# A change to a kernel

A Trainium2 kernel in raw Bass. Each change is traced through the code before it is run; then its result is given, and at the end why.

## The inputs

From the reference program:

~~~python
kernel_name = 'mk_adj_resnorm_d1_adj_r2_3b1262'
_drawn_inputs = setup_inputs
def setup_inputs(seed: int=0):
    np.random.seed(seed)
    _w = jnp.asarray
    def _rec_inputs():
        import jax
        import jax.numpy as jnp
        _gk = jax.random.key(seed)
        x = -0.0002928 + 1 * jax.random.normal(jax.random.fold_in(_gk, 1), (16, 512, 256), jnp.float32)
        _w = (1.0 + jnp.arange(512, dtype=jnp.float32)) ** (-0.5)
        _w = _w / _w.mean()
        _pij = jnp.clip(0.015625 * _w[:, None] * _w[None, :], 0.0, 1.0)
        _a = jax.random.uniform(jax.random.fold_in(_gk, 2), (16, 512, 512)) < _pij
        _a = jnp.logical_or(_a, jnp.swapaxes(_a, -1, -2))
        _a = jnp.logical_or(_a, jnp.eye(512, dtype=bool))
        _af = _a.astype(jnp.float32)
        _af = _af * jax.random.uniform(jax.random.fold_in(_gk, 3), (16, 512, 512), jnp.float32, 0.05, 1)
        adj = _af
        return (x, adj)
    x, adj = _rec_inputs()
    def _L0_gnn_setup():
        import jax, jax.numpy as jnp
        import numpy as np
        B, N, DIN, DOUT, K = (4, 1024, 256, 256, 3)
        key = jax.random.key(seed)
        ks = jax.random.split(key, 8)
        X = jax.random.normal(ks[0], (B, N, DIN), dtype=jnp.float32)
        A = jax.random.uniform(ks[1], (B, N, N), dtype=jnp.float32)
        Wv = jax.random.normal(ks[2], (DIN, DOUT), dtype=jnp.float32) * 0.02
        bv = jax.random.normal(ks[3], (DOUT,), dtype=jnp.float32) * 0.02
        aw = jax.random.normal(ks[4], (2 * DOUT, 1), dtype=jnp.float32) * 0.05
        ab = jax.random.normal(ks[5], (1,), dtype=jnp.float32) * 0.05
        Wk = jax.random.normal(ks[6], (K, DIN, DOUT), dtype=jnp.float32) * 0.02
        bk = jax.random.normal(ks[7], (K, DOUT), dtype=jnp.float32) * 0.02
        return {'X': X, 'A': A, 'Wv': Wv, 'bv': bv, 'aw': aw, 'ab': ab, 'Wk': Wk, 'bk': bk}
    _L0_gnn_all = _L0_gnn_setup()
    _L0_gnn_in = {k: v for k, v in _L0_gnn_all.items() if k in ('Wv', 'bv', 'aw', 'ab', 'Wk', 'bk')}
    del _L0_gnn_all
    return {'x': x, 'adj': adj, 'L0_gnn_Wv': _L0_gnn_in['Wv'], 'L0_gnn_bv': _L0_gnn_in['bv'], 'L0_gnn_aw': _L0_gnn_in['aw'], 'L0_gnn_ab': _L0_gnn_in['ab'], 'L0_gnn_Wk': _L0_gnn_in['Wk'], 'L0_gnn_bk': _L0_gnn_in['bk']}
def setup_inputs(seed=0):
    import zlib
    import numpy as np
    out = dict(_drawn_inputs(seed))
    spreads = {}
    factors = {'L0_gnn_Wv': 4.355, 'L0_gnn_bv': 23.591, 'L0_gnn_aw': 4.428}
    for name, (base, spread) in spreads.items():
        noise = np.random.default_rng([zlib.crc32(name.encode()), seed]).standard_normal(out[name].shape)
        drawn = base * np.exp(spread * noise) if base else spread * noise
        out[name] = jnp.asarray(drawn.astype(out[name].dtype))
    for name, factor in factors.items():
        out[name] = (out[name] * factor).astype(out[name].dtype)
    return out
~~~

## The kernel

This version passes the check below. Parts that the changes do not touch are left out, as marked.

~~~python
from contextlib import ExitStack
import concourse.bass as bass
from concourse import mybir
ALU = mybir.AluOpType
ACT = mybir.ActivationFunctionType
F32 = mybir.dt.float32
F32R = mybir.dt.float32r
P = 128
ROWSUM_EPS = 1e-12
LN_EPS = 1e-5
PAR = 2
WARM_UP = 4, 5
def build(nc, xT, adjT, x, WvT, a_bv, ab, Wk, bk, out):
    G, N, D = x.shape
    NB = N // P
    KB = D // P
    STEPS = Wk.shape[0]
    assert NB == 4 and KB == 2 and STEPS == 3 and G % 2 == 0
    WA = 2 * D
    WB = D + 2
    SJ, SI = D, D + 1
    U1 = D + 2
    PAIR = NB // 2
    HALF = N // 2
    xT_of = xT.rearrange("(q u) p k n -> q u p k n", u=PAR)
    adjT_of = adjT.rearrange("(q u) p b n -> q u p b n", u=PAR)
    x_of = x.rearrange("(q u) (p b) d -> q u p (b d)", u=PAR, b=NB)
    out_of = out.rearrange("(q u) (p b) d -> q u p (b d)", u=PAR, b=NB)
    def done(g4, n):
        return g4 + n
    with ExitStack() as ctx:
        def sb(name, shape, dt=F32):
            return ctx.enter_context(nc.sbuf_tensor(name, shape, dt))
        def ps(name, shape):
            return ctx.enter_context(nc.psum_tensor(name, shape, F32))
        def sem(name):
            return ctx.enter_context(nc.semaphore(name))
# ... lines 38 to 40 left out
        wvT = sb("wvT", [P, KB, D])
        a_bv_sb = sb("a_bv_sb", [P, KB, 3])
        bk_ab = sb("bk_ab", [STEPS, D + 2])
        ones = sb("ones", [P, P])
        bias_row = sb("bias_row", [P, WB])
# ... lines 46 to 51 left out
        g0s = [sb(f"g0s{u}", [P, NB, WB]) for u in range(PAR)]
        g1 = [sb(f"g1_{u}", [P, NB, D]) for u in range(PAR)]
        factors = [sb(f"factors{u}", [P, NB, 2]) for u in range(PAR)]
        g2_hi = [sb(f"g2_hi{u}", [P, NB, U1], F32R) for u in range(PAR)]
        g2_lo = [sb(f"g2_lo{u}", [P, NB, D], F32R) for u in range(PAR)]
        alpha = sb("alpha", [P, NB, N])
        al_hi = [sb(f"al_hi{u}", [P, NB, N], F32R) for u in range(PAR)]
# ... lines 59 to 73 left out
        shift = sb("shift", [P, NB])
        res = [sb(f"res{u}", [P, NB, D]) for u in range(PAR)]
        ps_a = ps("ps_a", [P, 2, WA])
        ps_b = ps("ps_b", [P, 512])
        ps_z = ps("ps_z", [P, N])
        ps_u = ps("ps_u", [P, NB, 512])
        w_loaded = sem("w_loaded")
        w12_loaded = sem("w12_loaded")
# ... lines 82 to 92 left out
        setup = sem("setup")
# ... lines 94 to 100 left out
        g2_ready = sem("g2_ready")
        g0s_ready = sem("g0s_ready")
        z_done = sem("z_done")
        factors_done = sem("factors_done")
        ones_ready = sem("ones_ready")
        exp_done = sem("exp_done")
        alpha_done = sem("alpha_done")
        alh_ready = sem("alh_ready")
        al_ready = sem("al_ready")
# ... lines 110 to 127 left out
        LOOPED = 4 * (G - 2)
        @block.sync
        def _(sp):
            def load_xT(q, u, first=False):
                if not first:
                    sp.wait_ge(x_split, done(8 * q + 4 * u, -4))
                sp.dma_start(xT_in[u][:, :, :], xT_of[q, u]).then_inc(xT_loaded[u], 16)
            def load_adj(q, u, first=False):
                if not first:
                    sp.wait_ge(alpha_done, done(8 * q + 4 * u, -4))
                sp.dma_start(adj_in[u][:, :, :], adjT_of[q, u]).then_inc(adj_loaded[u], 16)
            def load_x(q, u, first=False):
                if not first:
                    sp.wait_ge(y_done, done(8 * q + 4 * u, -4))
                sp.dma_start(x_in[u][:, :, :].rearrange("p b d -> p (b d)"), x_of[q, u]).then_inc(x_loaded[u], 16)
            sp.dma_start(wvT[:, :, :], WvT).then_inc(v_loaded, 16)
            sp.dma_start(w_raw[:, :, WA:WA + D], Wk[0].rearrange("(k p) n -> p k n", p=P)).then_inc(w_loaded, 16)
            sp.dma_start(bk_ab[:, 0:D], bk).then_inc(rows_loaded, 16)
            sp.wait_ge(zeroed, 1)
            sp.dma_start(bk_ab[0:1, D:D + 1], ab.rearrange("(o n) -> o n", o=1)).then_inc(rows_loaded, 16)
            for k in range(1, STEPS):
                sp.dma_start(w_raw[:, :, (k - 1) * D:k * D], Wk[k].rearrange("(k p) n -> p k n", p=P))\
                    .then_inc(w12_loaded, 16)
            load_xT(0, 1, first=True)
            load_adj(0, 0, first=True)
            load_adj(0, 1, first=True)
            for u in range(PAR):
                load_xT(1, u)
                load_adj(1, u)
                load_x(0, u, first=True)
            with sp.Fori(2, G // PAR, 1) as q:
                for u in range(PAR):
                    load_xT(q, u)
                    load_adj(q, u)
                    load_x(q - 1, u)
            for u in range(PAR):
                load_x(G // PAR - 1, u)
            results = [r[:, :, :].rearrange("p b d -> p (b d)") for r in res]
            sp.wait_ge(res_ready, 4 * G - 4)
            sp.dma_start(out_of[G // PAR - 1, 0], results[0]).then_inc(last_stored, 16)
            sp.wait_ge(res_ready, 4 * G - 2)
            sp.dma_start(out_of[G // PAR - 1, 1][:, 0:PAIR * D], results[1][:, 0:PAIR * D]).then_inc(last_stored, 16)
            sp.wait_ge(res_ready, 4 * G - 1)
            sp.wait_ge(last_block, 1)
            sp.dma_start(out_of[G // PAR - 1, 1][:, PAIR * D:], results[1][:, PAIR * D:]).then_inc(last_stored, 16)
            sp.wait_ge(stored[0], 8 * G - 16)
            sp.wait_ge(stored[1], 8 * G - 16)
            sp.wait_ge(last_stored, 48)
        @block.gpsimd
        def _(pool):
            nc.gpsimd.memset(bk_ab[:, D:D + 2], 0.0).then_inc(zeroed, 1)
            nc.gpsimd.memset(ident[:, :], 0.0).then_inc(zeroed, 1)
            nc.gpsimd.memset(ones[:, :], 1.0)
# ... lines 181 to 194 left out
            def mean(g4, half):
                rows = slice(2 * half, 2 * half + 2)
                pool.wait_ge(y_done, done(g4, 2 * half + 2))
                if half == 0 and (not isinstance(g4, int) or g4 > 0):
                    pool.wait_ge(norm_ready, g4)
                nc.gpsimd.tensor_scalar(minus_mean[:, rows], y_sum[:, rows], -1.0 / D, None, ALU.mult)\
                    .then_inc(mean_done, 2)
# ... lines 202 to 216 left out
            def both(g4):
                mean(g4, 0)
                mean(g4, 1)
                norm(g4, 0)
                norm(g4, 1)
# ... lines 222 to 227 left out
        def _(pe):
            def products_a(g4, u, blocks):
                for b in blocks:
                    if b >= 2 or not isinstance(g4, int) or g4 >= 4:
                        pe.wait_ge(g2_ready, done(g4, b - 1))
                    rows = slice(b * P, (b + 1) * P)
                    for k in range(KB):
                        bank = ps_a[:, b % 2, :]
                        nc.tensor.matmul(bank, xT_hi[u][:, k, rows], w_hi[:, k, 0:WA], start=k == 0, stop=False)
                        nc.tensor.matmul(bank, xT_hi[u][:, k, rows], w_lo[:, k, 0:WA], start=False, stop=False)
                        end = nc.tensor.matmul(bank, xT_lo[u][:, k, rows], w_hi[:, k, 0:WA], start=False,
                                               stop=k == KB - 1)
                    end.then_inc(wa_done, 1)
            def products_b(g4, u, b, start=False):
                if isinstance(g4, int) and g4 == 0 and b % 2 == 0:
                    pe.wait_ge(x_split, done(g4, b + 2))
                elif b == 0:
                    pe.wait_ge(x_split, done(g4, 4))
                if not start:
                    pe.wait_ge(g0s_ready, done(g4, b))
                elif g4 > 0:
                    pe.wait_ge(g0s_ready, done(g4, b - 3))
                rows = slice(b * P, (b + 1) * P)
                bank = ps_u[:, b, 0:WB] if start else ps_b[:, 0:WB]
                for k in range(KB):
                    cols = slice(WA, WA + WB)
                    nc.tensor.matmul(bank, xT_hi[u][:, k, rows], w_hi[:, k, cols], start=k == 0, stop=False)
                    nc.tensor.matmul(bank, xT_hi[u][:, k, rows], w_lo[:, k, cols], start=False, stop=False)
                    end = nc.tensor.matmul(bank, xT_lo[u][:, k, rows], w_hi[:, k, cols], start=False,
                                           stop=k == KB - 1)
                end.then_inc(wb_done, 1)
            def spread_si(g4, u):
                pe.wait_ge(g0s_ready, done(g4, 4))
                if not isinstance(g4, int) or g4 > 0:
                    pe.wait_ge(exp_done, g4)
                for b in range(NB):
                    end = nc.tensor.transpose(ps_z[:, b * P:(b + 1) * P],
                                              g0s[u][:, b, SI:SI + 1].to_broadcast([P, P]), ident[:, :])
                end.then_inc(z_done, 4)
            def apply_1(g4, u, b, after_first=False, sources=range(NB)):
                if sources[0] == 0:
                    if after_first:
                        pe.wait_ge(v_done, done(g4, b - 3))
                    elif not isinstance(g4, int) or g4 > 0:
                        pe.wait_ge(h_done, done(g4, b - 3))
                    else:
                        pe.wait_ge(g0s_ready, done(4, b + 1))
                cols = slice(b * P, (b + 1) * P)
                for j in sources:
                    if b == 0 and j % 2 == 0:
                        pe.wait_ge(al_ready, done(g4, j + 2))
                        pe.wait_ge(g2_ready, done(g4, j + 2))
                    nc.tensor.matmul(ps_u[:, b, 0:U1], al_hi[u][:, j, cols], g2_hi[u][:, j, :], start=j == 0,
                                     stop=False)
                    nc.tensor.matmul(ps_u[:, b, 0:D], al_hi[u][:, j, cols], g2_lo[u][:, j, :], start=False,
                                     stop=False)
                    end = nc.tensor.matmul(ps_u[:, b, 0:U1], al_lo[u][:, j, cols], g2_hi[u][:, j, :], start=False,
                                           stop=j == NB - 1)
                if NB - 1 in sources:
                    end.then_inc(t1_done, 1)
            def apply_2(g4, u, b, sources=range(NB), bank=None):
                pe.wait_ge(v_ready, done(g4, max(sources) + 1))
                bank = ps_u[:, b, 0:D] if bank is None else bank
                cols = slice(b * P, (b + 1) * P)
                for j in sources:
                    nc.tensor.matmul(bank, al_hi[u][:, j, cols], v_hi[u][:, j, :], start=j == 0, stop=False)
                    nc.tensor.matmul(bank, al_hi[u][:, j, cols], v_lo[u][:, j, :], start=False, stop=False)
                    end = nc.tensor.matmul(bank, al_lo[u][:, j, cols], v_hi[u][:, j, :], start=False,
                                           stop=j == NB - 1)
                if NB - 1 in sources:
                    end.then_inc(t2_done, 1)
            ALL = range(NB)
            def warm_up(products):
                for _ in range(products):
                    nc.tensor.matmul(ps_a[:, 0, 0:P], ident[:, :], ident[:, :], start=True, stop=True)
            pe.wait_ge(ident_ready, 1)
            warm_up(WARM_UP[0])
            pe.wait_ge(v_loaded, 32)
            for k in range(KB):
                for e in range(KB):
                    end = nc.tensor.matmul(ps_z[:, 2 * k:2 * k + 2], wvT[:, e, k * P:(k + 1) * P], a_bv_sb[:, e, 0:2],
                                           start=e == 0, stop=e == KB - 1)
            end.then_inc(score_done, 1)
            warm_up(WARM_UP[1])
            pe.wait_ge(w_ready, 1)
            products_b(0, 0, 0, start=True)
            products_b(0, 0, 1, start=True)
            pe.wait_ge(rows_loaded, 32)
            nc.tensor.matmul(ps_b[:, 0:D + 2], ones[0:STEPS, :], bk_ab[:, :], start=True, stop=False)
            for e in range(KB):
                end = nc.tensor.matmul(ps_b[:, D:D + 2], a_bv_sb[:, e, 2:3].to_broadcast([P, P]), a_bv_sb[:, e, 0:2],
                                       start=False, stop=e == KB - 1)
            end.then_inc(bias_done, 1)
            products_b(0, 0, 2, start=True)
            products_b(0, 0, 3, start=True)
            pe.wait_ge(w_ready, 2)
            products_a(0, 0, [0])
            spread_si(0, 0)
            products_a(0, 0, ALL[1:3])
            products_b(4, 1, 0, start=True)
            products_b(4, 1, 1, start=True)
            products_a(0, 0, ALL[3:])
            products_b(4, 1, 2, start=True)
            products_b(4, 1, 3, start=True)
            pe.wait_ge(ones_ready, 2)
            for b in ALL:
                apply_1(0, 0, b, sources=ALL[:2])
            spread_si(4, 1)
            products_a(4, 1, [0])
            for b in ALL:
                apply_1(0, 0, b, sources=ALL[2:])
            with pe.Fori(0, LOOPED, 8) as pair4:
                for u in range(PAR):
                    g4 = pair4 + 4 * u
                    products_a(g4 + 4, 1 - u, ALL[1:3])
                    products_b(g4 + 8, u, 0)
                    products_a(g4 + 4, 1 - u, ALL[3:])
                    apply_2(g4, u, 0)
                    apply_2(g4, u, 1)
                    apply_2(g4, u, 2)
                    products_b(g4 + 8, u, 1)
                    apply_2(g4, u, 3)
                    products_b(g4 + 8, u, 2)
                    apply_1(g4 + 4, 1 - u, 0)
                    products_b(g4 + 8, u, 3)
                    apply_1(g4 + 4, 1 - u, 1)
                    spread_si(g4 + 8, u)
                    apply_1(g4 + 4, 1 - u, 2)
                    products_a(g4 + 8, u, [0])
                    apply_1(g4 + 4, 1 - u, 3)
# ... lines 358 to 360 left out
            for b in ALL:
                apply_1(LOOPED + 4, 1, b, after_first=b == 3)
            pe.wait_ge(g0s_ready, 4 * G)
            apply_2(LOOPED, 0, 3, bank=ps_b[:, 0:D])
            for sources in (ALL[:2], ALL[2:]):
                for b in ALL:
                    if sources[0] == 0:
                        pe.wait_ge(v_done, done(LOOPED + 4, b + 1))
                    apply_2(LOOPED + 4, 1, b, sources)
        @block.scalar
        def _(act):
            def split_x(g4, u, loads):
                act.wait_ge(xT_loaded[u], loads)
                if not isinstance(g4, int) or g4 >= 8:
                    act.wait_ge(wa_done, done(g4, -4))
                nc.scalar.activation(xT_hi[u][:, :, :], xT_in[u][:, :, :], ACT.Copy).then_inc(xh_ready, 4)
            def leave_a(g4, u, b):
                act.wait_ge(wa_done, done(g4, b + 1))
                if b == 0 and (not isinstance(g4, int) or g4 >= 8):
                    act.wait_ge(t1_done, done(g4, -4))
                    act.wait_ge(v_done, done(g4, -4))
                nc.scalar.activation(g2_hi[u][:, b, 0:D], ps_a[:, b % 2, D:WA], ACT.Copy)
                nc.scalar.activation(g1[u][:, b, :], ps_a[:, b % 2, 0:D], ACT.Copy).then_inc(g1_ready, 1)
            def factor(g4, u):
                act.wait_ge(g0s_ready, done(g4, 4))
                if not isinstance(g4, int) or g4 >= 8:
                    act.wait_ge(denom_done, done(g4, -4))
                nc.scalar.activation(factors[u][:, :, :], g0s[u][:, :, D:WB], ACT.Exp, scale=0.2)\
                    .then_inc(factors_done, 4)
            def exponential(g4, u, b):
                if b == 0:
                    act.wait_ge(z_done, done(g4, 4))
                    if not isinstance(g4, int) or g4 > 0:
                        act.wait_ge(al_ready, g4)
                nc.scalar.activation(alpha[:, b, :], ps_z[:, :], ACT.Exp, scale=-0.8, bias=g0s[u][:, b, SJ:SJ + 1])\
                    .then_inc(exp_done, 1)
            def alpha_high(g4, u, half):
                act.wait_ge(alpha_done, done(g4, 2 * half + 2))
                if half == 0 and (not isinstance(g4, int) or g4 >= 8):
                    act.wait_ge(t2_done, done(g4, -4))
                rows = slice(2 * half, 2 * half + 2)
                nc.scalar.activation(al_hi[u][:, rows, :], alpha[:, rows, :], ACT.Copy).then_inc(alh_ready, 2)
            def v_high(g4, u, half):
                act.wait_ge(v_done, done(g4, 2 * half + 2))
                if half == 0 and (not isinstance(g4, int) or g4 >= 8):
                    act.wait_ge(t2_done, done(g4, -4))
                rows = slice(2 * half, 2 * half + 2)
                nc.scalar.activation(v_hi[u][:, rows, :], v[u][:, rows, :], ACT.Copy).then_inc(vh_ready, 2)
            def deviation(g4, u, b, stores=0):
                act.wait_ge(mean_done, done(g4, b + 1))
                if b == 0 and (not isinstance(g4, int) or g4 >= 8):
                    act.wait_ge(stored[u], stores)
                nc.scalar.activation(res[u][:, b, :], y[u][:, b, :], ACT.Square, bias=minus_mean[:, b:b + 1],
                                     accum_out=dev_sum[:, b:b + 1]).then_inc(dev_done, 1)
            def deviations(g4, u, half, stores=0):
                deviation(g4, u, 2 * half, stores)
                deviation(g4, u, 2 * half + 1)
            def normalise(g4, u, half, blocks=2):
                act.wait_ge(norm_ready, done(g4, 2 * half + 2))
                for b in range(2 * half, 2 * half + blocks):
                    nc.scalar.activation(res[u][:, b, :], y[u][:, b, :], ACT.Identity, bias=shift[:, b:b + 1],
                                         scale=rstd[:, b:b + 1]).then_inc(res_ready, 1)
            def store(q, g4, u):
                act.wait_ge(res_ready, done(g4, 4))
                act.dma_start(out_of[q, u], res[u][:, :, :].rearrange("p b d -> p (b d)")).then_inc(stored[u], 16)
# ... lines 426 to 436 left out
            nc.scalar.activation(xT_hi[0][:, :, HALF:N], xT_in[0][:, :, HALF:N], ACT.Copy).then_inc(xh_ready, 2)
            act.wait_ge(w12_loaded, 32)
            nc.scalar.activation(w_hi[:, :, 0:WA], w_raw[:, :, 0:WA], ACT.Copy).then_inc(w_hi_ready, 1)
            split_x(4, 1, 16)
# ... lines 441 to 455 left out
            def finish(q, g4, u):
                normalise(g4, u, 0)
                normalise(g4, u, 1)
                store(q, g4, u)
            def step(q, g4, u, first=False, prepare=True, split=True, xT_loads=0, stores=0):
                leave_a(g4 + 4, 1 - u, 0)
                v_high(g4, u, 0)
                leave_a(g4 + 4, 1 - u, 1)
                v_high(g4, u, 1)
                leave_a(g4 + 4, 1 - u, 2)
                leave_a(g4 + 4, 1 - u, 3)
                alpha_high(g4 + 4, 1 - u, 0)
                alpha_high(g4 + 4, 1 - u, 1)
                if not first:
                    deviations(g4 - 4, 1 - u, 1)
                    finish(q, g4 - 4, 1 - u)
                if prepare:
                    factor(g4 + 8, u)
                if split:
                    split_x(g4 + 12, 1 - u, xT_loads)
                if prepare:
                    for b in range(NB):
                        exponential(g4 + 8, u, b)
                deviations(g4, u, 0, stores)
            LAST = G // PAR - 1
            step(0, 0, 0, first=True, xT_loads=32)
            step(0, 4, 1, xT_loads=48)
# ... lines 483 to 488 left out
            v_high(LOOPED, 0, 0)
            leave_a(LOOPED + 4, 1, 1)
            v_high(LOOPED, 0, 1)
            leave_a(LOOPED + 4, 1, 2)
            alpha_high(LOOPED + 4, 1, 0)
            leave_a(LOOPED + 4, 1, 3)
            alpha_high(LOOPED + 4, 1, 1)
            deviations(LOOPED - 4, 1, 1)
            finish(LAST - 1, LOOPED - 4, 1)
            v_high(LOOPED + 4, 1, 0)
            deviations(LOOPED, 0, 0, 16 * LAST)
# ... lines 500 to 508 left out
        def _(dve):
            def split_x(g4, u):
                dve.wait_ge(x_split, g4)
                dve.wait_ge(xh_ready, done(g4, 4))
                nc.vector.tensor_tensor(xT_lo[u][:, :, :], xT_in[u][:, :, :], xT_hi[u][:, :, :].bitcast(F32),
                                        ALU.subtract).then_inc(x_split, 4)
            def leave_b(g4, u, b, start=False):
                dve.wait_ge(wb_done, done(g4, b + 1))
                if not isinstance(g4, int) or g4 >= 8:
                    dve.wait_ge(h_done, done(g4, b - 7))
                bank = ps_u[:, b, 0:WB] if start else ps_b[:, 0:WB]
                nc.vector.tensor_tensor(g0s[u][:, b, :], bank, bias_row[:, :], ALU.add)\
                    .then_inc(g0s_ready, 1)
            def g2_low(g4, u, b):
                dve.wait_ge(g1_ready, done(g4, b + 1))
                nc.vector.tensor_tensor(g2_lo[u][:, b, :], ps_a[:, b % 2, D:WA], g2_hi[u][:, b, 0:D].bitcast(F32),
                                        ALU.subtract).then_inc(g2_ready, 1)
            def times_adj(g4, u, half, loads=0):
                dve.wait_ge(exp_done, done(g4, 2 * half + 2))
                if half == 0:
                    dve.wait_ge(factors_done, done(g4, 4))
                    dve.wait_ge(adj_loaded[u], loads)
                for b in (2 * half, 2 * half + 1):
                    nc.vector.scalar_tensor_tensor(alpha[:, b, :], alpha[:, b, :], factors[u][:, b, 0:1],
                                                   adj_in[u][:, b, :], ALU.max, ALU.mult).then_inc(alpha_done, 1)
            def alpha_low(g4, u, half):
                dve.wait_ge(alh_ready, done(g4, 2 * half + 2))
                rows = slice(2 * half, 2 * half + 2)
                nc.vector.tensor_tensor(al_lo[u][:, rows, :], alpha[:, rows, :], al_hi[u][:, rows, :].bitcast(F32),
                                        ALU.subtract).then_inc(al_ready, 2)
            def row_sums(g4, u, half):
                rows = slice(2 * half, 2 * half + 2)
                dve.wait_ge(t1_done, done(g4, 2 * half + 2))
                nc.vector.scalar_tensor_tensor(denom[:, rows], factors[u][:, rows, 1], ROWSUM_EPS, ps_u[:, rows, D],
                                               ALU.mult, ALU.add).then_inc(denom_done, 2)
            def invert(g4, u, half):
                rows = slice(2 * half, 2 * half + 2)
                dve.wait_ge(denom_done, done(g4, 2 * half + 2))
                nc.vector.reciprocal(rcp[u][:, rows], denom[:, rows]).then_inc(rcp_done, 2)
            def combine(g4, u, half):
                dve.wait_ge(rcp_done, done(g4, 2 * half + 2))
                for b in range(2 * half, 2 * half + 2):
                    nc.vector.scalar_tensor_tensor(v[u][:, b, :], ps_u[:, b, 0:D], rcp[u][:, b:b + 1], g1[u][:, b, :],
                                                   ALU.mult, ALU.add).then_inc(v_done, 1)
            def v_low(g4, u, half):
                dve.wait_ge(vh_ready, done(g4, 2 * half + 2))
                rows = slice(2 * half, 2 * half + 2)
                nc.vector.tensor_tensor(v_lo[u][:, rows, :], v[u][:, rows, :], v_hi[u][:, rows, :].bitcast(F32),
                                        ALU.subtract).then_inc(v_ready, 2)
            def hidden(g4, u, b, bank=None):
                dve.wait_ge(t2_done, done(g4, b + 1))
                bank = ps_u[:, b, 0:D] if bank is None else bank
                nc.vector.scalar_tensor_tensor(h[:, b, :], bank, rcp[u][:, b:b + 1], g0s[u][:, b, 0:D],
                                               ALU.mult, ALU.add).then_inc(h_done, 1)
            def residual(g4, u, b, loads):
                dve.wait_ge(h_done, done(g4, b + 1))
                if b == 0:
                    dve.wait_ge(x_loaded[u], loads)
                    if not isinstance(g4, int) or g4 > 0:
                        dve.wait_ge(mean_done, g4)
                    if not isinstance(g4, int) or g4 >= 8:
                        dve.wait_ge(res_ready, done(g4, -4))
                nc.vector.scalar_tensor_tensor(y[u][:, b, :], h[:, b, :], 0.0, x_in[u][:, b, :], ALU.max, ALU.add,
                                               accum_out=y_sum[:, b:b + 1]).then_inc(y_done, 1)
            dve.wait_ge(score_done, 1)
            for a, scale in enumerate((1.0, -1.0)):
                nc.vector.tensor_scalar(w_raw[:, :, WA + D + a],
                                        ps_z[:, 0:2 * KB].rearrange("p (k a) -> p k a", a=2)[:, :, a], scale, None,
                                        ALU.mult).then_inc(setup, 1)
            def first_split(half):
                nodes = slice(half * HALF, (half + 1) * HALF)
                dve.wait_ge(xh_ready, 2 * half + 2)
                nc.vector.tensor_tensor(xT_lo[0][:, :, nodes], xT_in[0][:, :, nodes],
                                        xT_hi[0][:, :, nodes].bitcast(F32), ALU.subtract).then_inc(x_split, 2)
# ... lines 583 to 588 left out
            nc.vector.tensor_tensor(w_lo[:, :, 0:WA], w_raw[:, :, 0:WA], w_hi[:, :, 0:WA].bitcast(F32), ALU.subtract)\
                .then_inc(w_ready, 1)
            dve.wait_ge(bias_done, 1)
            nc.vector.tensor_copy(bias_row[:, 0:WB], ps_b[:, 0:WB]).then_inc(setup, 1)
            dve.wait_ge(setup, 3)
            nc.vector.tensor_tensor(bias_row[:, SJ:SJ + 1], bias_row[:, SJ:SJ + 1], bias_row[:, SI:SI + 1], ALU.add)\
                .then_inc(setup, 1)
            dve.wait_ge(setup, 4)
            nc.vector.memset(bias_row[:, SI:SI + 1], 0.0).then_inc(setup, 1)
            dve.wait_ge(setup, 5)
            leave_b(0, 0, 0, start=True)
            leave_b(0, 0, 1, start=True)
# ... lines 601 to 615 left out
            row_sums(0, 0, 0)
            invert(0, 0, 0)
            combine(0, 0, 0)
            def step(g4, u, prepare=True, split=True, x_loads=0, adj_loads=0):
                g2_low(g4 + 4, 1 - u, 0)
                row_sums(g4, u, 1)
                invert(g4, u, 1)
                combine(g4, u, 1)
                g2_low(g4 + 4, 1 - u, 1)
                v_low(g4, u, 0)
                v_low(g4, u, 1)
                g2_low(g4 + 4, 1 - u, 2)
                times_adj(g4 + 4, 1 - u, 1)
                g2_low(g4 + 4, 1 - u, 3)
                hidden(g4, u, 0)
                if prepare:
                    leave_b(g4 + 8, u, 0)
                alpha_low(g4 + 4, 1 - u, 0)
                hidden(g4, u, 1)
                if prepare:
                    leave_b(g4 + 8, u, 1)
                alpha_low(g4 + 4, 1 - u, 1)
                hidden(g4, u, 2)
                residual(g4, u, 0, x_loads)
                hidden(g4, u, 3)
                if prepare:
                    leave_b(g4 + 8, u, 2)
                residual(g4, u, 1, x_loads)
                residual(g4, u, 2, x_loads)
                if prepare:
                    leave_b(g4 + 8, u, 3)
                residual(g4, u, 3, x_loads)
                if split:
                    split_x(g4 + 12, 1 - u)
                if prepare:
                    times_adj(g4 + 8, u, 0, adj_loads)
                row_sums(g4 + 4, 1 - u, 0)
                invert(g4 + 4, 1 - u, 0)
                combine(g4 + 4, 1 - u, 0)
            step(0, 0, x_loads=16, adj_loads=32)
            step(4, 1, x_loads=16, adj_loads=32)
            with dve.Fori(8, LOOPED - 8, 8) as pair4:
                for u in range(PAR):
                    step(pair4 + 4 * u, u, x_loads=2 * pair4 + 16, adj_loads=2 * pair4 + 32)
            step(LOOPED - 8, 0, x_loads=8 * G - 16, adj_loads=8 * G)
            step(LOOPED - 4, 1, split=False, x_loads=8 * G - 16, adj_loads=8 * G)
            g2_low(LOOPED + 4, 1, 0)
            row_sums(LOOPED, 0, 1)
            invert(LOOPED, 0, 1)
            combine(LOOPED, 0, 1)
            g2_low(LOOPED + 4, 1, 1)
            v_low(LOOPED, 0, 0)
            v_low(LOOPED, 0, 1)
            g2_low(LOOPED + 4, 1, 2)
            times_adj(LOOPED + 4, 1, 1)
            alpha_low(LOOPED + 4, 1, 0)
            g2_low(LOOPED + 4, 1, 3)
# ... lines 673 to 683 left out
            row_sums(LOOPED + 4, 1, 1)
            invert(LOOPED + 4, 1, 1)
            combine(LOOPED + 4, 1, 1)
            hidden(LOOPED, 0, 3, bank=ps_b[:, 0:D])
            residual(LOOPED, 0, 3, 8 * G)
            v_low(LOOPED + 4, 1, 1)
            def last_mean(b):
                dve.wait_ge(y_done, done(LOOPED + 4, b + 1))
                if b == 0:
                    dve.wait_ge(norm_ready, LOOPED + 4)
                nc.vector.tensor_scalar(minus_mean[:, b:b + 1], y_sum[:, b:b + 1], -1.0 / D, None, ALU.mult)\
                    .then_inc(mean_done, 1)
# ... lines 696 to 710 left out
def kernel(x, adj, L0_gnn_Wv, L0_gnn_bv, L0_gnn_aw, L0_gnn_ab, L0_gnn_Wk, L0_gnn_bk):
# ... lines 712 to 715 left out
    G, N, D = x.shape
    NB, KB = N // P, D // P
    xT = np.ascontiguousarray(x.reshape(G, P, NB, KB, P).transpose(0, 4, 3, 2, 1)).reshape(G, P, KB, N)
    adjT = np.ascontiguousarray(adj.reshape(G, P, NB, P, NB).transpose(0, 3, 4, 2, 1)).reshape(G, P, NB, N)
    WvT = np.asarray(L0_gnn_Wv).T.reshape(KB, P, D).transpose(1, 0, 2)
    aw, bv = np.asarray(L0_gnn_aw).reshape(2, KB, P), np.asarray(L0_gnn_bv).reshape(1, KB, P)
    a_bv = np.concatenate([aw, bv]).transpose(2, 1, 0)
# ... lines 723 to 726 left out
    ins = [nc.dram_tensor(f"{k}_dram", a.shape, mybir.dt.from_np(a.dtype), kind="ExternalInput").ap()
           for k, a in arrays.items()]
    out = nc.dram_tensor("out_dram", x.shape, F32, kind="ExternalOutput").ap()
    build(nc, *ins, out)
    r = run_bass_kernel_spmd(nc, [{f"{k}_dram": a for k, a in arrays.items()}], core_ids=[0])
    return r.results[0]["out_dram"]
~~~

## The check

Each version is built for the chip and then run in the instruction-level simulator with its race detector on. The run must end, and the outputs must be finite and agree with the reference within bounds. A version can fail by a data race, a semaphore race, a deadlock, NaN or inf, wrong values, a read of memory that it has not written, or a refusal by the build. The simulator fills memory that was never written with NaN and refuses most reads of bytes that still belong to an earlier tile.

## Change 1, to the kernel above

~~~diff
--- before.py
+++ after.py
@@ -10,7 +10,8 @@
 LN_EPS = 1e-5
 PAR = 2
 WARM_UP = 4, 5
-def build(nc, xT, adjT, x, WvT, a_bv, ab, Wk, bk, out):
+SQUARE = 32
+def build(nc, xT, adjT, x, WvT, a_bv, ab, Wk, bk, si_row, out):
     G, N, D = x.shape
     NB = N // P
     KB = D // P
@@ -25,6 +26,7 @@
     xT_of = xT.rearrange("(q u) p k n -> q u p k n", u=PAR)
     adjT_of = adjT.rearrange("(q u) p b n -> q u p b n", u=PAR)
     x_of = x.rearrange("(q u) (p b) d -> q u p (b d)", u=PAR, b=NB)
+    row_of = si_row.rearrange("o (b q f) -> q (o b) f", b=NB, f=SQUARE)
     out_of = out.rearrange("(q u) (p b) d -> q u p (b d)", u=PAR, b=NB)
     def done(g4, n):
         return g4 + n
@@ -52,6 +54,8 @@
         g0s = [sb(f"g0s{u}", [P, NB, WB]) for u in range(PAR)]
         g1 = [sb(f"g1_{u}", [P, NB, D]) for u in range(PAR)]
         factors = [sb(f"factors{u}", [P, NB, 2]) for u in range(PAR)]
+        si_turn = sb("si_turn", [P, SQUARE])
+        si_wide = sb("si_wide", [P, N])
         g2_hi = [sb(f"g2_hi{u}", [P, NB, U1], F32R) for u in range(PAR)]
         g2_lo = [sb(f"g2_lo{u}", [P, NB, D], F32R) for u in range(PAR)]
         alpha = sb("alpha", [P, NB, N])
@@ -74,8 +78,7 @@
         shift = sb("shift", [P, NB])
         res = [sb(f"res{u}", [P, NB, D]) for u in range(PAR)]
         ps_a = ps("ps_a", [P, 2, WA])
-        ps_b = ps("ps_b", [P, 512])
-        ps_z = ps("ps_z", [P, N])
+        ps_b = ps("ps_b", [P, 2, 512])
         ps_u = ps("ps_u", [P, NB, 512])
         w_loaded = sem("w_loaded")
         w12_loaded = sem("w12_loaded")
@@ -101,6 +104,9 @@
         g2_ready = sem("g2_ready")
         g0s_ready = sem("g0s_ready")
         z_done = sem("z_done")
+        si_turned = sem("si_turned")
+        si_row_stored = sem("si_row_stored")
+        si_spread = sem("si_spread")
         factors_done = sem("factors_done")
         ones_ready = sem("ones_ready")
         exp_done = sem("exp_done")
@@ -151,17 +157,40 @@
             load_xT(0, 1, first=True)
             load_adj(0, 0, first=True)
             load_adj(0, 1, first=True)
-            for u in range(PAR):
-                load_xT(1, u)
-                load_adj(1, u)
-                load_x(0, u, first=True)
-            with sp.Fori(2, G // PAR, 1) as q:
-                for u in range(PAR):
-                    load_xT(q, u)
-                    load_adj(q, u)
-                    load_x(q - 1, u)
-            for u in range(PAR):
-                load_x(G // PAR - 1, u)
+            def spread_si(g4):
+                sp.wait_ge(si_turned, done(g4, -4))
+                for quarter in range(P // SQUARE):
+                    sp.dma_start(row_of[quarter], si_turn[quarter * SQUARE:quarter * SQUARE + NB, :])\
+                        .then_inc(si_row_stored, 16)
+                sp.wait_ge(si_row_stored, 16 * g4 - 64)
+                sp.dma_start(si_wide[:, :], si_row.to_broadcast([P, N])).then_inc(si_spread, 16)
+            load_xT(1, 0)
+            load_adj(1, 0)
+            load_x(0, 0, first=True)
+            load_xT(1, 1)
+            load_x(0, 1, first=True)
+            load_adj(1, 1)
+            spread_si(8)
+            load_x(1, 0)
+            load_xT(2, 0)
+            load_adj(2, 0)
+            spread_si(12)
+            load_x(1, 1)
+            load_xT(2, 1)
+            with sp.Fori(1, G // PAR - 2, 1) as q:
+                load_adj(q + 1, 1)
+                spread_si(8 * q + 8)
+                load_x(q + 1, 0)
+                load_xT(q + 2, 0)
+                load_adj(q + 2, 0)
+                spread_si(8 * q + 12)
+                load_x(q + 1, 1)
+                load_xT(q + 2, 1)
+            load_adj(G // PAR - 1, 1)
+            spread_si(4 * G - 8)
+            load_x(G // PAR - 1, 0)
+            spread_si(4 * G - 4)
+            load_x(G // PAR - 1, 1)
             results = [r[:, :, :].rearrange("p b d -> p (b d)") for r in res]
             sp.wait_ge(res_ready, 4 * G - 4)
             sp.dma_start(out_of[G // PAR - 1, 0], results[0]).then_inc(last_stored, 16)
@@ -244,11 +273,11 @@
                 elif b == 0:
                     pe.wait_ge(x_split, done(g4, 4))
                 if not start:
-                    pe.wait_ge(g0s_ready, done(g4, b))
+                    pe.wait_ge(g0s_ready, done(g4, b - 1))
                 elif g4 > 0:
                     pe.wait_ge(g0s_ready, done(g4, b - 3))
                 rows = slice(b * P, (b + 1) * P)
-                bank = ps_u[:, b, 0:WB] if start else ps_b[:, 0:WB]
+                bank = ps_u[:, b, 0:WB] if start else ps_b[:, b % 2, 0:WB]
                 for k in range(KB):
                     cols = slice(WA, WA + WB)
                     nc.tensor.matmul(bank, xT_hi[u][:, k, rows], w_hi[:, k, cols], start=k == 0, stop=False)
@@ -256,12 +285,12 @@
                     end = nc.tensor.matmul(bank, xT_lo[u][:, k, rows], w_hi[:, k, cols], start=False,
                                            stop=k == KB - 1)
                 end.then_inc(wb_done, 1)
-            def spread_si(g4, u):
+            def spread_early_si(g4, u):
                 pe.wait_ge(g0s_ready, done(g4, 4))
-                if not isinstance(g4, int) or g4 > 0:
+                if g4 > 0:
                     pe.wait_ge(exp_done, g4)
                 for b in range(NB):
-                    end = nc.tensor.transpose(ps_z[:, b * P:(b + 1) * P],
+                    end = nc.tensor.transpose(ps_b[:, 0, b * P:(b + 1) * P],
                                               g0s[u][:, b, SI:SI + 1].to_broadcast([P, P]), ident[:, :])
                 end.then_inc(z_done, 4)
             def apply_1(g4, u, b, after_first=False, sources=range(NB)):
@@ -305,7 +334,7 @@
             pe.wait_ge(v_loaded, 32)
             for k in range(KB):
                 for e in range(KB):
-                    end = nc.tensor.matmul(ps_z[:, 2 * k:2 * k + 2], wvT[:, e, k * P:(k + 1) * P], a_bv_sb[:, e, 0:2],
+                    end = nc.tensor.matmul(ps_b[:, 1, 2 * k:2 * k + 2], wvT[:, e, k * P:(k + 1) * P], a_bv_sb[:, e, 0:2],
                                            start=e == 0, stop=e == KB - 1)
             end.then_inc(score_done, 1)
             warm_up(WARM_UP[1])
@@ -313,16 +342,16 @@
             products_b(0, 0, 0, start=True)
             products_b(0, 0, 1, start=True)
             pe.wait_ge(rows_loaded, 32)
-            nc.tensor.matmul(ps_b[:, 0:D + 2], ones[0:STEPS, :], bk_ab[:, :], start=True, stop=False)
+            nc.tensor.matmul(ps_b[:, 0, 0:D + 2], ones[0:STEPS, :], bk_ab[:, :], start=True, stop=False)
             for e in range(KB):
-                end = nc.tensor.matmul(ps_b[:, D:D + 2], a_bv_sb[:, e, 2:3].to_broadcast([P, P]), a_bv_sb[:, e, 0:2],
+                end = nc.tensor.matmul(ps_b[:, 0, D:D + 2], a_bv_sb[:, e, 2:3].to_broadcast([P, P]), a_bv_sb[:, e, 0:2],
                                        start=False, stop=e == KB - 1)
             end.then_inc(bias_done, 1)
             products_b(0, 0, 2, start=True)
             products_b(0, 0, 3, start=True)
             pe.wait_ge(w_ready, 2)
             products_a(0, 0, [0])
-            spread_si(0, 0)
+            spread_early_si(0, 0)
             products_a(0, 0, ALL[1:3])
             products_b(4, 1, 0, start=True)
             products_b(4, 1, 1, start=True)
@@ -332,26 +361,26 @@
             pe.wait_ge(ones_ready, 2)
             for b in ALL:
                 apply_1(0, 0, b, sources=ALL[:2])
-            spread_si(4, 1)
+            spread_early_si(4, 1)
             products_a(4, 1, [0])
             for b in ALL:
                 apply_1(0, 0, b, sources=ALL[2:])
+            pe.wait_ge(exp_done, 8)
             with pe.Fori(0, LOOPED, 8) as pair4:
                 for u in range(PAR):
                     g4 = pair4 + 4 * u
                     products_a(g4 + 4, 1 - u, ALL[1:3])
                     products_b(g4 + 8, u, 0)
                     products_a(g4 + 4, 1 - u, ALL[3:])
+                    products_b(g4 + 8, u, 1)
+                    products_b(g4 + 8, u, 2)
                     apply_2(g4, u, 0)
+                    products_b(g4 + 8, u, 3)
                     apply_2(g4, u, 1)
                     apply_2(g4, u, 2)
-                    products_b(g4 + 8, u, 1)
                     apply_2(g4, u, 3)
-                    products_b(g4 + 8, u, 2)
                     apply_1(g4 + 4, 1 - u, 0)
-                    products_b(g4 + 8, u, 3)
                     apply_1(g4 + 4, 1 - u, 1)
-                    spread_si(g4 + 8, u)
                     apply_1(g4 + 4, 1 - u, 2)
                     products_a(g4 + 8, u, [0])
                     apply_1(g4 + 4, 1 - u, 3)
@@ -361,7 +390,7 @@
             for b in ALL:
                 apply_1(LOOPED + 4, 1, b, after_first=b == 3)
             pe.wait_ge(g0s_ready, 4 * G)
-            apply_2(LOOPED, 0, 3, bank=ps_b[:, 0:D])
+            apply_2(LOOPED, 0, 3, bank=ps_b[:, 0, 0:D])
             for sources in (ALL[:2], ALL[2:]):
                 for b in ALL:
                     if sources[0] == 0:
@@ -388,11 +417,15 @@
                 nc.scalar.activation(factors[u][:, :, :], g0s[u][:, :, D:WB], ACT.Exp, scale=0.2)\
                     .then_inc(factors_done, 4)
             def exponential(g4, u, b):
-                if b == 0:
+                early = isinstance(g4, int) and g4 < 8
+                if b == 0 and early:
                     act.wait_ge(z_done, done(g4, 4))
-                    if not isinstance(g4, int) or g4 > 0:
+                    if g4 > 0:
                         act.wait_ge(al_ready, g4)
-                nc.scalar.activation(alpha[:, b, :], ps_z[:, :], ACT.Exp, scale=-0.8, bias=g0s[u][:, b, SJ:SJ + 1])\
+                elif b == 0:
+                    act.wait_ge(si_spread, 4 * g4 - 16)
+                    act.wait_ge(al_ready, g4)
+                nc.scalar.activation(alpha[:, b, :], ps_b[:, 0, :] if early else si_wide[:, :], ACT.Exp, scale=-0.8, bias=g0s[u][:, b, SJ:SJ + 1])\
                     .then_inc(exp_done, 1)
             def alpha_high(g4, u, half):
                 act.wait_ge(alpha_done, done(g4, 2 * half + 2))
@@ -467,16 +500,16 @@
                 alpha_high(g4 + 4, 1 - u, 0)
                 alpha_high(g4 + 4, 1 - u, 1)
                 if not first:
-                    deviations(g4 - 4, 1 - u, 1)
                     finish(q, g4 - 4, 1 - u)
                 if prepare:
                     factor(g4 + 8, u)
                 if split:
                     split_x(g4 + 12, 1 - u, xT_loads)
+                deviations(g4, u, 0, stores)
+                deviations(g4, u, 1)
                 if prepare:
                     for b in range(NB):
                         exponential(g4 + 8, u, b)
-                deviations(g4, u, 0, stores)
             LAST = G // PAR - 1
             step(0, 0, 0, first=True, xT_loads=32)
             step(0, 4, 1, xT_loads=48)
@@ -493,7 +526,6 @@
             alpha_high(LOOPED + 4, 1, 0)
             leave_a(LOOPED + 4, 1, 3)
             alpha_high(LOOPED + 4, 1, 1)
-            deviations(LOOPED - 4, 1, 1)
             finish(LAST - 1, LOOPED - 4, 1)
             v_high(LOOPED + 4, 1, 0)
             deviations(LOOPED, 0, 0, 16 * LAST)
@@ -516,9 +548,15 @@
                 dve.wait_ge(wb_done, done(g4, b + 1))
                 if not isinstance(g4, int) or g4 >= 8:
                     dve.wait_ge(h_done, done(g4, b - 7))
-                bank = ps_u[:, b, 0:WB] if start else ps_b[:, 0:WB]
+                bank = ps_u[:, b, 0:WB] if start else ps_b[:, b % 2, 0:WB]
                 nc.vector.tensor_tensor(g0s[u][:, b, :], bank, bias_row[:, :], ALU.add)\
                     .then_inc(g0s_ready, 1)
+            def turn_si(g4, u):
+                dve.wait_ge(g0s_ready, done(g4, 4))
+                if not isinstance(g4, int) or g4 >= 12:
+                    dve.wait_ge(si_row_stored, 16 * g4 - 128)
+                scores = g0s[u][:, :, SI:SI + 1].rearrange("p b o -> p o b")
+                nc.vector.transpose(si_turn[:, :], scores.to_broadcast([P, SQUARE // NB, NB])).then_inc(si_turned, 4)
             def g2_low(g4, u, b):
                 dve.wait_ge(g1_ready, done(g4, b + 1))
                 nc.vector.tensor_tensor(g2_lo[u][:, b, :], ps_a[:, b % 2, D:WA], g2_hi[u][:, b, 0:D].bitcast(F32),
@@ -573,7 +611,7 @@
             dve.wait_ge(score_done, 1)
             for a, scale in enumerate((1.0, -1.0)):
                 nc.vector.tensor_scalar(w_raw[:, :, WA + D + a],
-                                        ps_z[:, 0:2 * KB].rearrange("p (k a) -> p k a", a=2)[:, :, a], scale, None,
+                                        ps_b[:, 1, 0:2 * KB].rearrange("p (k a) -> p k a", a=2)[:, :, a], scale, None,
                                         ALU.mult).then_inc(setup, 1)
             def first_split(half):
                 nodes = slice(half * HALF, (half + 1) * HALF)
@@ -589,7 +627,7 @@
             nc.vector.tensor_tensor(w_lo[:, :, 0:WA], w_raw[:, :, 0:WA], w_hi[:, :, 0:WA].bitcast(F32), ALU.subtract)\
                 .then_inc(w_ready, 1)
             dve.wait_ge(bias_done, 1)
-            nc.vector.tensor_copy(bias_row[:, 0:WB], ps_b[:, 0:WB]).then_inc(setup, 1)
+            nc.vector.tensor_copy(bias_row[:, 0:WB], ps_b[:, 0, 0:WB]).then_inc(setup, 1)
             dve.wait_ge(setup, 3)
             nc.vector.tensor_tensor(bias_row[:, SJ:SJ + 1], bias_row[:, SJ:SJ + 1], bias_row[:, SI:SI + 1], ALU.add)\
                 .then_inc(setup, 1)
@@ -624,34 +662,35 @@
                 g2_low(g4 + 4, 1 - u, 1)
                 v_low(g4, u, 0)
                 v_low(g4, u, 1)
+                if prepare:
+                    leave_b(g4 + 8, u, 0)
                 g2_low(g4 + 4, 1 - u, 2)
                 times_adj(g4 + 4, 1 - u, 1)
-                g2_low(g4 + 4, 1 - u, 3)
-                hidden(g4, u, 0)
-                if prepare:
-                    leave_b(g4 + 8, u, 0)
-                alpha_low(g4 + 4, 1 - u, 0)
-                hidden(g4, u, 1)
                 if prepare:
                     leave_b(g4 + 8, u, 1)
-                alpha_low(g4 + 4, 1 - u, 1)
-                hidden(g4, u, 2)
-                residual(g4, u, 0, x_loads)
-                hidden(g4, u, 3)
+                g2_low(g4 + 4, 1 - u, 3)
                 if prepare:
                     leave_b(g4 + 8, u, 2)
-                residual(g4, u, 1, x_loads)
-                residual(g4, u, 2, x_loads)
+                alpha_low(g4 + 4, 1 - u, 0)
                 if prepare:
                     leave_b(g4 + 8, u, 3)
+                    turn_si(g4 + 8, u)
+                hidden(g4, u, 0)
+                alpha_low(g4 + 4, 1 - u, 1)
+                hidden(g4, u, 1)
+                residual(g4, u, 0, x_loads)
+                hidden(g4, u, 2)
+                residual(g4, u, 1, x_loads)
+                hidden(g4, u, 3)
+                residual(g4, u, 2, x_loads)
                 residual(g4, u, 3, x_loads)
                 if split:
                     split_x(g4 + 12, 1 - u)
-                if prepare:
-                    times_adj(g4 + 8, u, 0, adj_loads)
                 row_sums(g4 + 4, 1 - u, 0)
                 invert(g4 + 4, 1 - u, 0)
                 combine(g4 + 4, 1 - u, 0)
+                if prepare:
+                    times_adj(g4 + 8, u, 0, adj_loads)
             step(0, 0, x_loads=16, adj_loads=32)
             step(4, 1, x_loads=16, adj_loads=32)
             with dve.Fori(8, LOOPED - 8, 8) as pair4:
@@ -684,7 +723,7 @@
             row_sums(LOOPED + 4, 1, 1)
             invert(LOOPED + 4, 1, 1)
             combine(LOOPED + 4, 1, 1)
-            hidden(LOOPED, 0, 3, bank=ps_b[:, 0:D])
+            hidden(LOOPED, 0, 3, bank=ps_b[:, 0, 0:D])
             residual(LOOPED, 0, 3, 8 * G)
             v_low(LOOPED + 4, 1, 1)
             def last_mean(b):
@@ -727,6 +766,7 @@
     ins = [nc.dram_tensor(f"{k}_dram", a.shape, mybir.dt.from_np(a.dtype), kind="ExternalInput").ap()
            for k, a in arrays.items()]
     out = nc.dram_tensor("out_dram", x.shape, F32, kind="ExternalOutput").ap()
-    build(nc, *ins, out)
+    si_row = nc.dram_tensor("si_row", [1, N], F32, kind="Internal").ap()
+    build(nc, *ins, si_row, out)
     r = run_bass_kernel_spmd(nc, [{f"{k}_dram": a for k, a in arrays.items()}], core_ids=[0])
     return r.results[0]["out_dram"]
~~~

### Trace

1. Hunks in order.
 - `SQUARE = 32`, and new argument `si_row`, a DRAM row [1, 512].
 - `row_of`: view [4 quarters, 4 blocks, 32] of that row.
 - New SBUF `si_turn` [128, 32] and `si_wide` [128, 512].
 - `ps_z` goes and `ps_b` becomes two banks, so PSUM stays at 2+2+4 = 8 banks.
 - New semaphores `si_turned`, `si_row_stored`, `si_spread`.
 - Sync queue: new `spread_si` (four stores and one broadcast load), with the load order rearranged.
 - PE: `products_b` alternates banks and waits for `b - 1`; the spread by transposes stays only for groups 0 and 4; score and bias products move to `ps_b` banks 1 and 0; `pe.wait_ge(exp_done, 8)` before the loop; the loop body is reordered.
 - Scalar: `exponential` reads `si_wide` from group 8 on; both `deviations` halves run in their own step.
 - Vector: `leave_b` alternates banks, new `turn_si`, and the order inside `step` changes (`leave_b` before `hidden`, `times_adj` half 0 last).
 - Tail: `hidden(LOOPED, 0, 3)` reads `ps_b[:, 0, 0:D]`; `kernel` makes the Internal tensor.

2. `row_of` and the stores. The row index is b*128 + q*32 + f. The DVE transpose works on 32×32 blocks. In quarter q, input column c holds block c % 4, because the input is 8 repeats of 4 scores. Output row 32q + b, column f, is then the score of block b at partition 32q + f. The store takes rows 32q to 32q+3 into `row_of[q]` of shape [4, 32]. Shape and placement agree.

3. Is `si_row_stored` ambiguous? Group 8 issues four stores of 16 each, total 64, and the wait is 16*8 - 64 = 64. Group 12 waits for 128. Later stores need `si_turned` at 8, and `turn_si(12)` itself waits for 16*12 - 128 = 64, so only full totals are ever waited for. It closes.

4. Is `si_wide` or `si_row` overwritten under a reader? `spread_si(12)` needs `si_turned` at 8, from `turn_si(12)` in vector step(4, 1). Earlier in that step `times_adj(8, 0, 1)` waits for `exp_done` at 12, so all four exponentials of group 8 have read `si_wide`. They had waited for `si_spread` at 4*8 - 16 = 16, so the row was fully read too. Closed by `dve.wait_ge(exp_done, done(g4, 2 * half + 2))`.

5. PSUM `ps_b`. For g4 = 8, b = 0 the wait is `g0s_ready` at 7, and b = 1 at 8. Bank 0's earlier users are the bias product and the two early spreads. The spread for group 4 waits for `exp_done` at 4, and the loop is entered only at `exp_done` 8. Within a group, block 2 waits for g4 + 1, which is block 0 having left; block 3 waits for g4 + 2, block 1 having left. In a middle group, block 0 waits for g4 - 1, which is the previous group's block 2. Each reuse has its wait.

6. The score product in bank 1 is read by the two `setup` tensor_scalars. The first reuse of bank 1 is block 1 of group 8, far after `w_ready` and the later `g0s_ready` values on the same vector chain. It closes.

7. The reordered vector step, run for step(0, 0). The order is now `g2_low(4,1,0)`, `row_sums(0,0,1)`, `invert`, `combine`, `g2_low(4,1,1)`, `v_low(0,0,0)`, `v_low(0,0,1)`, and then, with `prepare` true, `leave_b(8, 0, 0)`. Only after three further `leave_b` calls and `turn_si` comes `hidden(0, 0, 0)`.

8. What does `leave_b(8, 0, 0)` wait for? First `wb_done` at 9, which PE's `products_b(8, 0, 0)` can supply: its waits are `x_split` at 12 and `g0s_ready` at 7. Then the unchanged lines `if not isinstance(g4, int) or g4 >= 8:` and `dve.wait_ge(h_done, done(g4, b - 7))`. With g4 = 8 and b = 0 the branch is taken and the value is 8 + 0 - 7 = 1.

9. Who raises `h_done` to 1? The only printed increment is in `hidden`: `ALU.mult, ALU.add).then_inc(h_done, 1)`, on the vector queue. Could one have run in the left-out prologue? `hidden(0, 0, 0)` waits for `t2_done` at 1. That comes from `apply_2(0, 0, 0)`, which waits for `v_ready` at 4. `v_ready` is raised by 2 in each of `v_low(0, 0, 0)` and `v_low(0, 0, 1)`, both inside this very step. A `hidden` before the step could not be satisfied, so `h_done` is 0 here.

10. The vector queue is in order and the wait stands ahead of `hidden(0, 0, 0)` on the same queue. In the old order `hidden(g4, u, 0)` preceded `leave_b(g4 + 8, u, 0)`, so the value 1 was already due. Now the wait for 1 can never be met. The wait is also a real need: `g0s` has two buffers, group 8 shares `g0s[0]` with group 0, and `hidden(0,0,0)` still has to read `g0s[u][:, b, 0:D]`.

11. Effect on other queues. PE goes on to `products_b(8, 0, 2)`, which waits for `g0s_ready` at 9, given only by the stuck `leave_b(8, 0, 0)`; `apply_2(0, 0, 0)` stands behind it. Scalar waits in `leave_a(4,1,·)`, `alpha_high` or `deviation`. Sync waits for `si_turned` or earlier. Pool waits for `y_done`. No queue outside vector increments `h_done`, so nothing frees it. A middle trip has the same form: step g4 waits for g4 + 1 before its own `hidden`.

12. Remaining places. Scalar's `deviations(g4, u, 0)` and `(g4, u, 1)` before `exponential(g4 + 8)` need all four residuals of g4; these precede `times_adj(g4 + 8, u, 0)` in the new vector order, so no second cycle is seen. Reading `si_wide` in `activation` is an ordinary SBUF input. The transposing instruction takes a fp32 input with a step-0 dimension; the Trainium skill does not state a rule against it and gives 32×32 blocks as its form, which leaves a small chance of refusal. The bodies of `kernel` and `norm` are partly left out and do not bear on `h_done`.

13. Weighing. The certain fault is the self-wait on `h_done` in the vector step, met in the first step on every schedule. Before that point the new PSUM uses are ordered, and the new DMA chain has not begun. The forecast is that the run stops with all engines waiting, vector at `leave_b(8, 0, 0)` for `h_done` 1.

Verdict before the run: it deadlocks (chance of passing: 2 in 100).

### Result

The version deadlocked.

~~~text
DeadlockException: Deadlock detected!
simulate(): machine quiescent with 44 timeline(s) still parked — deadlock:
  core 0 I-1104: parked on SemWait { wait: SyncWait { sync_type: semaphore, id: 134, ant_name: Some("alpha_done"), wait_mode: sem_ge_imm, wait_value: Some(8), wait_reg: None }, receive_overhead_ns: 4 }
  core 0 I-1602: parked on SemWait { wait: SyncWait { sync_type: semaphore, id: 144, ant_name: Some("h_done"), wait_mode: sem_ge_imm, wait_value: Some(1), wait_reg: None }, receive_overhead_ns: 7 }
  core 0 I-233: parked on SemWait { wait: SyncWait { sync_type: semaphore, id: 145, ant_name: Some("y_done"), wait_mode: sem_ge_imm, wait_value: Some(2), wait_reg: None }, receive_overhead_ns: 8 }
  core 0 I-533: parked on SemWait { wait: SyncWait { sync_type: semaphore, id: 126, ant_name: Some("g0s_ready"), wait_mode: sem_ge_reg, wait_value: None, wait_reg: Some("PE_tmp_530") }, receive_overhead_ns: 29 }
[cut]
~~~

## Trying a fix

Steps 8 to 10 found it: I-1602 is `leave_b(8, 0, 0)` waiting for `h_done` 1, ahead of `hidden(0, 0, 0)`. I-533's `g0s_ready` fits step 11's PE wait. `hidden` must precede `leave_b` per block, and PE must issue `apply_2` accordingly; deleting the wait would expose `g0s`.

~~~diff
--- before.py
+++ after.py
@@ -374,9 +374,9 @@
                     products_a(g4 + 4, 1 - u, ALL[3:])
                     products_b(g4 + 8, u, 1)
+                    apply_2(g4, u, 0)
+                    apply_2(g4, u, 1)
                     products_b(g4 + 8, u, 2)
-                    apply_2(g4, u, 0)
+                    apply_2(g4, u, 2)
                     products_b(g4 + 8, u, 3)
-                    apply_2(g4, u, 1)
-                    apply_2(g4, u, 2)
                     apply_2(g4, u, 3)
                     apply_1(g4 + 4, 1 - u, 0)
@@ -663,24 +663,24 @@
                 v_low(g4, u, 0)
                 v_low(g4, u, 1)
+                g2_low(g4 + 4, 1 - u, 2)
+                times_adj(g4 + 4, 1 - u, 1)
+                g2_low(g4 + 4, 1 - u, 3)
+                hidden(g4, u, 0)
                 if prepare:
                     leave_b(g4 + 8, u, 0)
-                g2_low(g4 + 4, 1 - u, 2)
-                times_adj(g4 + 4, 1 - u, 1)
+                alpha_low(g4 + 4, 1 - u, 0)
+                hidden(g4, u, 1)
                 if prepare:
                     leave_b(g4 + 8, u, 1)
-                g2_low(g4 + 4, 1 - u, 3)
+                alpha_low(g4 + 4, 1 - u, 1)
+                hidden(g4, u, 2)
                 if prepare:
                     leave_b(g4 + 8, u, 2)
-                alpha_low(g4 + 4, 1 - u, 0)
+                residual(g4, u, 0, x_loads)
+                hidden(g4, u, 3)
                 if prepare:
                     leave_b(g4 + 8, u, 3)
                     turn_si(g4 + 8, u)
-                hidden(g4, u, 0)
-                alpha_low(g4 + 4, 1 - u, 1)
-                hidden(g4, u, 1)
-                residual(g4, u, 0, x_loads)
-                hidden(g4, u, 2)
                 residual(g4, u, 1, x_loads)
-                hidden(g4, u, 3)
                 residual(g4, u, 2, x_loads)
                 residual(g4, u, 3, x_loads)
~~~

Each `leave_b(g4 + 8, u, b)` now follows its `hidden(g4, u, b)`. On PE, block 2 follows `apply_2(g4, u, 0)` and block 3 follows `apply_2(g4, u, 1)`, so their `g0s_ready` counts are reachable. Counts and space stay unchanged. The risk is what the deadlock hid: the first run of the transpose, the DRAM round trip through `si_row` and the moved deviations. Their printed waits close, so passing is likelier than not. Chance of passing: 77 in 100.

The patched version passed the check.

The run confirms the order within each block and, in the simulator and not on a chip, the DRAM round trip, the `transpose` and the moved deviations. The patch cures the fault. It gives up running `leave_b` and `turn_si` ahead of `hidden`, and `products_b` blocks 2 and 3 as early as the change had them; block 1 stays ahead of `apply_2`. The Vector and PE hunks were not tested alone.

## Why change 1 failed

The rule is that a wait cannot be met by an increment behind it on an in-order queue. The Trainium skill calls VectorE's queue strict FIFO and lists unsatisfiable semaphore waits as a cause of hangs (Debugging Trainium Hangs), so a chip would hang too. The kernel before the change held the same `h_done` wait, and was protected by `hidden(g4, u, b)` standing ahead of `leave_b(g4 + 8, u, b)`.

The trace in hindsight. The forecast was right. Steps 7 to 10 decided it: `v_low(0, 0, 1)` brings `v_ready` to 4 inside the step, so no `hidden` can have run earlier. Step 9 handled the left-out Vector prologue by argument, not by a guess.

Step 11 found `products_b(8, 0, 2)` waiting for 9 with `apply_2(0, 0, 0)` behind it, but treated that as a consequence. By the code it is a loop that blocks even with the Vector order restored, which is why PE needed a hunk too; that loop alone was not run.

The doubt in step 12 about a refusal of the transpose was already settled by the first run, since the build let it through to the simulator. The new transfers and values, which the failing version did not reach, passed in the patched version, which agrees with steps 2 to 4.

To carry over. When work is moved earlier on an in-order queue, take each wait in the moved block and find its increment, checking that it does not stand behind the wait on the same queue. Then repeat this through the other engine that feeds the increment.
